# A change to a kernel

A Trainium2 kernel in Tile for eight cores. Each change is traced through the code before it is run; then its result is given, and at the end why.

## The inputs

From the reference program:

~~~python
kernel_name = 'mk_audio_tower_d1_tok_audfeat256_r4_dcadad'
~~~

The reference program's inputs, by name, type and shape, before any split over the cores:

~~~text
x: bfloat16 [32, 256, 128]
L0_tok_filt: bfloat16 [8, 128]
L0_tok_W_k: bfloat16 [1024, 64]
L0_tok_b_k: bfloat16 [64]
L0_attn_Wq: bfloat16 [64, 64]
L0_attn_bq: bfloat16 [64]
L0_attn_Wk: bfloat16 [64, 64]
L0_attn_bk: bfloat16 [64]
L0_attn_Wv: bfloat16 [64, 64]
L0_attn_bv: bfloat16 [64]
L0_attn_Wo: bfloat16 [64, 64]
L0_attn_bo: bfloat16 [64]
L0_ffn_Wg: bfloat16 [64, 8]
L0_ffn_bg: bfloat16 [8]
L0_ffn_bias: bfloat16 [8]
L0_ffn_W1: bfloat16 [8, 64, 128]
L0_ffn_b1: bfloat16 [8, 128]
L0_ffn_W2: bfloat16 [8, 128, 64]
L0_ffn_b2: bfloat16 [8, 64]
~~~

## The kernel

This version passes the check below.

~~~python
from contextlib import ExitStack
import concourse.bass as bass
import concourse.tile as tile
from concourse import mybir
from concourse.libnrt import (
    PhysicalAddress,
    get_dma_mask_from_physical,
    logical_to_physical_core_id,
)
F32 = mybir.dt.float32
BF16 = mybir.dt.bfloat16
ACT = mybir.ActivationFunctionType
ALU = mybir.AluOpType
AX = mybir.AxisListType
ENG = mybir.EngineType
R = 124
CORES = ("core_a", "core_b", "hbm")
ORDER = """
C.00.P C.01.P R.00.D BS.100.D X.11.P BA.100.D X.10.P R.01.D WT..P LV.100.A XE.10.D XE.11.A XC.100.G BS.101.D
RS.100.A C.10.P WC..A BA.101.D HN.100.D HB.0.G LV.101.A XC.101.D WF..P TP.100.P R.10.D RS.101.A C.11.P AW..D
HN.101.G HT.100.A BS.110.D BA.110.D TP.101.P VW..D R.11.A GP.00.P XC.110.G LV.110.A HT.101.D VP.00.P GS.00.A
HB.1.G BS.111.D VP.01.P RS.110.A GP.01.P VO.00.D S.00.P VO.01.A BA.111.D GS.01.A HN.110.G ST.00.P MX.00.D
LV.111.A XC.111.G TP.110.P RS.111.A S.01.P M1.0.G HT.110.D ST.01.P DG.00.G HN.111.D GP.10.P MX.01.D VP.10.P
M2.0.G TP.111.P GS.10.A SD.00.P HT.111.D S.10.P DG.01.G EX.00.A VO.10.D VP.11.P GP.11.P MX.10.D SD.01.P
VO.11.A GS.11.A PV.00.P M1.1.G ST.10.P EX.01.A RC.00.D S.11.P DG.10.G RM.00.D ST.11.P AT.00.D M2.1.G SD.10.P
MX.11.D H2.00.G PV.01.P EX.10.A RC.01.D BS.200.D DG.11.G RM.01.D BA.200.D F.2.P PV.10.P AT.01.D SD.11.P
LV.200.A XC.200.D RC.10.D RS.200.A H2.01.D EX.11.A RM.10.D HN.200.D BS.201.D AT.10.A F.2.P TP.200.P PV.11.P
BA.201.D HT.200.D LV.201.A XC.201.G RC.11.D H2.10.D Z.003.P RS.201.A RM.11.D BS.210.D Z.000.P HN.201.G U.003.A
Z.002.P BA.210.D AT.11.D TP.201.P XC.210.G LV.210.A Z.001.P H2.11.D U.000.A HT.201.D BS.211.D RS.210.A GT.0.P
U.002.A Z.011.P BA.211.D HN.210.G GL.0.D Z.010.P GM.0.D LV.211.A XC.211.G Z.012.P U.011.D U.001.A TP.210.P
DL.0.G Z.013.P RS.211.A U.010.A HT.210.D Y.00.P HN.211.G U.013.D Z.102.P GE.0.A U.012.A TP.211.P RR.0.G
Z.101.P SL.0.D HT.211.D Y.01.P WU.0.G U.102.A RQ.0.D Y.02.P CW.0.D U.101.A GT.1.P CY.01.D DC.02.G CT.0.P
Z.111.P CY.02.A Z.110.P GL.1.D CY.00.D Z.103.P CE.0.A U.111.A Y.03.P GM.1.D CB.02.P U.103.A CY.03.D CB.00.P
DL.1.G CB.01.P GE.1.A SL.1.D U.110.D Z.100.P RR.1.G OB.00.A CB.03.P WU.1.G U.100.A RQ.1.D Z.113.P OB.01.D
CW.1.G Z.112.P U.113.D SN.0.G Y.10.P U.112.A CT.1.P Y.11.P DC.12.G CY.10.D CE.1.A Y.12.P Y.13.P CY.11.D
CY.12.A CB.10.P CY.13.D CB.11.P CB.12.P OB.10.A CB.13.P OB.11.A SN.1.G
"""
def input_shard_spec():
    return {"x": (CORES, None, None)}
def kernel(tc: tile.TileContext, ins: dict, outs: list) -> None:
    nc = tc.nc
    out = outs[0]
    v, s, g, t = nc.vector, nc.scalar, nc.gpsimd, nc.tensor
    W = {k[3:]: a for k, a in ins.items() if k.startswith("L0_")}
    with (
        tc.sbuf_pool(name="cst", bufs=1) as cst,
        tc.sbuf_pool(name="wk", bufs=2) as wk,
        tc.psum_pool(name="ps", bufs=7) as ps,
        tc.psum_pool(name="pw", bufs=1) as pw,
    ):
        T = {}
        def psum(shape, name, dt=F32):
            return ps.tile(shape, dt, name=name, tag="s")
        def sb(shape, name, dt=F32, bufs=2):
            return wk.tile(shape, dt, name=name, bufs=bufs)
        def evac(eng, dst, src):
            if eng == "D":
                v.tensor_copy(dst, src)
            else:
                s.copy(dst, src)
        def half(h, key, b, make):
            if (key, h) not in T:
                T[key, h] = make()
            return T[key, h][:, 2 * b : 2 * b + 2]
        xin = cst.tile([128, 2, 2, 256], BF16, name="xin")
        filt = cst.tile([8, 128], BF16, name="filt")
        wtok = cst.tile([128, 8, 64], BF16, name="wtok")
        bkb = cst.tile([128, 64], BF16, name="bkb")
        wqb = cst.tile([64, 65], BF16, name="wqb")
        wkb = cst.tile([64, 65], BF16, name="wkb")
        wvb = cst.tile([64, 65], BF16, name="wvb")
        wo = cst.tile([64, 64], BF16, name="wo")
        woT = cst.tile([64, 64], BF16, name="woT")
        bob = cst.tile([128, 64], BF16, name="bob")
        ident = cst.tile([128, 128], BF16, name="ident")
        oinv = cst.tile([128, 128], BF16, name="oinv")
        ones = cst.tile([128, 128], BF16, name="ones")
        zero = cst.tile([128, 512], BF16, name="zero")
        eps = cst.tile([128, 1], F32, name="eps")
        xT = [cst.tile([128, 2, 2, 132], BF16, name=f"xT{h}") for h in range(2)]
        hna = [cst.tile([128, 4, 128], BF16, name=f"hna{i}") for i in range(4)]
        cpad = [cst.tile([128, 128], BF16, name=f"cpad{i}") for i in range(2)]
        aw = cst.tile([128, 128], BF16, name="aw")
        vow = cst.tile([128, 67], BF16, name="vow")
        w1 = cst.tile([128, 8, 128], BF16, name="w1")
        w2 = cst.tile([128, 8, 64], BF16, name="w2")
        wg = cst.tile([128, 8], BF16, name="wg")
        b2 = cst.tile([128, 4, 64], BF16, name="b2")
        hda = cst.tile([128, 16, 4 * R + 4], BF16, name="hda")
        tie = cst.tile([1, 8], BF16, name="tie")
        wp = cst.tile([128, 8, 64], BF16, name="wp")
        def keep_warm(n):
            warm = pw.tile([128, 512], F32, name="warm")
            for _ in range(n):
                t.matmul(warm[:], ones[:], zero[:], start=True, stop=True)
        def xpose(h, b):
            T["xp", h, b] = xp = psum([128, 2, 128], "xp", BF16)
            for c in range(2):
                t.transpose(xp[:, c, :], xin[:, h, b, c * 128 : c * 128 + 128], ident[:])
        def X_(h, b, e):
            xpose(h, b)
        def XE(h, b, e):
            evac(e, xT[h][:, b, :, 0:128], T["xp", h, b][:])
        def scale_filter(a, b):
            v.tensor_tensor(
                wp[:, a:b], wtok[:, a:b], T["fT"][:, a:b].unsqueeze(2).broadcast_to([128, b - a, 64]), op=ALU.mult
            )
        def C(h, b, e):
            hp = T["hp", h, b] = psum([128, 2, 64], "hp")
            for f in range(8):
                for c in range(2):
                    m = (c + f) // 2
                    t.matmul(
                        hp[:, c, :], xT[h][:, b, (c + f) % 2, m : m + 128], wp[:, f, :],
                        start=(f, c) == (0, 0), stop=False,
                    )
            t.matmul(hp[:], oinv[:], bkb[:].unsqueeze(1).broadcast_to([128, 2, 64]), start=False, stop=True)
        def R_(h, b, e):
            h1 = half(h, "h1", b, lambda: sb([128, 4, 64], f"h1{h}"))
            if e == "D":
                v.tensor_scalar(h1, T["hp", h, b][:], 0.0, None, op0=ALU.max)
            else:
                s.activation(h1, T["hp", h, b][:], ACT.Relu)
        def WT(e):
            T["woT"] = psum([64, 64], "woT_ps", BF16)
            t.transpose(T["woT"][:], wo[:], ident[0:64, 0:64])
        def WC(e):
            evac(e, woT[:], T["woT"][:])
        def WF(e):
            T["wps"] = wps = psum([65, 130], "wps")
            t.matmul(wps[:, 0:64], wqb[:], wkb[:, 0:64], start=True, stop=True)
            t.matmul(wps[:, 64:128], wvb[:], woT[:], start=True, stop=True)
            t.matmul(wps[:, 128:129], wqb[:], ident[0:64, 0:1], start=True, stop=True)
            t.matmul(wps[:, 129:130], wkb[:], ident[0:64, 0:1], start=True, stop=True)
        def AW(e):
            evac(e, aw[0:65, 0:64], T["wps"][:, 0:64])
        def VW(e):
            evac(e, vow[0:65, 0:64], T["wps"][:, 64:128])
            evac(e, vow[0:65, 65:67], T["wps"][:, 128:130])
        def BS(l, h, b, e):
            src = T[f"h{l}", h]
            T["st", l, h, b] = st = sb([128, 2, 6], f"st{h}", bufs=4)
            for k in range(2):
                v.bn_stats(st[:, k, :], src[:, 2 * b + k, :])
        def BA(l, h, b, e):
            T["mv", l, h, b] = mv = sb([128, 2, 2], f"mv{h}", bufs=4)
            for k in range(2):
                v.bn_aggr(mv[:, k, :], T["st", l, h, b][:, k, :])
        def XC(l, h, b, e):
            T["xc", l, h, b] = xc = sb([128, 2, 64], f"xc{h}", bufs=4)
            (v if e == "D" else g).tensor_tensor(
                xc[:], T[f"h{l}", h][:, 2 * b : 2 * b + 2],
                T["mv", l, h, b][:, :, 0:1].broadcast_to([128, 2, 64]), op=ALU.subtract,
            )
        def LV(l, h, b, e):
            T["lv", l, h, b] = lv = sb([128, 2], f"lv{h}", bufs=4)
            s.activation(lv[:], T["mv", l, h, b][:, :, 1], ACT.Ln, bias=eps[:])
        def RS(l, h, b, e):
            T["rstd", l, h, b] = rstd = sb([128, 2, 1], f"rstd{h}", bufs=4)
            s.activation(rstd[:, :, 0], T["lv", l, h, b][:], ACT.Exp, scale=-0.5)
        def HN(l, h, b, e):
            (v if e == "D" else g).tensor_tensor(
                hna[2 * l - 2 + h][:, 2 * b : 2 * b + 2, 0:64], T["xc", l, h, b][:],
                T["rstd", l, h, b][:].broadcast_to([128, 2, 64]), op=ALU.mult,
            )
        def TP(l, h, b, e):
            T["tp", l, h, b] = tp = psum([128, 2, 128], "tp", BF16)
            for k in range(2):
                t.transpose(tp[:, k, :], hna[2 * l - 2 + h][:, 2 * b + k, :], ident[:])
        def HT(l, h, b, e):
            hT = half(h, f"hT{l}", b, lambda: sb([128, 4, 128], f"hT{h}", BF16))
            evac(e, hT, T["tp", l, h, b][:])
        def HB(h, e):
            T["hb", h] = hb = sb([128, 4, 64], f"hb{h}")
            (v if e == "D" else g).tensor_tensor(
                hb[:], T["h1", h][:], bob[:].unsqueeze(1).broadcast_to([128, 4, 64]), op=ALU.add
            )
        def GP(h, b, e):
            T["gp", h, b] = gp = psum([128, 2, 128], "gp")
            t.matmul(gp[:], aw[:], T["hT1", h][:, 2 * b : 2 * b + 2, :], start=True, stop=True)
        def GS(h, b, e):
            gs = half(h, "gs", b, lambda: sb([128, 4, 128], f"gs{h}", BF16))
            evac(e, gs, T["gp", h, b][:])
        def VP(h, b, e):
            T["vp", h, b] = vp = psum([128, 2, 67], "vp")
            for k in range(2):
                t.matmul(vp[:, k, :], T["hT1", h][:, 2 * b + k, :], vow[:], start=True, stop=True)
        def VO(h, b, e):
            vo = half(h, "vo", b, lambda: sb([128, 4, 67], f"vo{h}", BF16))
            evac(e, vo, T["vp", h, b][:])
        def M1(h, e):
            T["ne", h] = ne = sb([128, 4, 2], f"ne{h}")
            g.tensor_scalar(ne[:], T["vo", h][:, :, 65:67], 0.0, None, op0=ALU.is_equal)
        def M2(h, e):
            T["nz", h] = nz = sb([128, 4], f"nz{h}")
            g.tensor_tensor(nz[:], T["ne", h][:, :, 0], T["ne", h][:, :, 1], op=ALU.add)
        def S_(h, b, e):
            hT, gs = T["hT1", h], T["gs", h]
            T["sp", h, b] = sp = psum([128, 2, 2, 128], "sp")
            for c in range(2):
                t.matmul(sp[:, c], gs[:, 2 * b + c, :], hT[:, 2 * b : 2 * b + 2, :], start=True, stop=True)
        def MX(h, b, e):
            T["nm", h, b] = nm = sb([128, 2, 1], f"nm{h}")
            v.tensor_reduce(nm[:], T["sp", h, b][:, :, :, 0:R], axis=AX.XY, op=ALU.max, negate=True)
        def DG(h, b, e):
            T["dg", h, b] = dg = sb([128, 2, 128], f"dg{h}", BF16)
            g.affine_select(
                out=dg[:], in_=T["nm", h, b][:].broadcast_to([128, 2, 128]), compare_op=ALU.is_equal,
                fill=0.0, base=0, pattern=[[0, 2], [-1, 128]], channel_multiplier=1,
            )
        def ST(h, b, e):
            hT, gs = T["hT1", h], T["gs", h]
            T["st", h, b] = st = psum([128, 2, 256], "stp")
            for c in range(2):
                t.matmul(st[:, c], hT[:, 2 * b + c, :], gs[:, 2 * b : 2 * b + 2, :], start=c == 0, stop=False)
        def SD(h, b, e):
            d = T["dg", h, b][:].rearrange("p c m -> p (c m)").unsqueeze(1).broadcast_to([128, 2, 256])
            t.matmul(T["st", h, b][:], ones[:], d, start=False, stop=True)
        def EX(h, b, e):
            T["pb", h, b] = pb = sb([128, 2, 256], f"pb{h}", BF16)
            s.activation(pb[:], T["st", h, b][:], ACT.Exp, scale=0.125)
        def PV(h, b, e):
            T["po", h, b] = po = psum([128, 2, 65], "po")
            vo, pb = T["vo", h], T["pb", h, b]
            for c in range(2):
                for cc in range(2):
                    t.matmul(
                        po[:, c, :], pb[0:R, cc, c * 128 : c * 128 + 128], vo[0:R, 2 * b + cc, 0:65],
                        start=cc == 0, stop=cc == 1,
                    )
        def RC(h, b, e):
            T["rs", h, b] = rs = sb([128, 2, 1], f"rs{h}")
            v.reciprocal(rs[:], T["po", h, b][:, :, 64:65])
        def RM(h, b, e):
            T["rm", h, b] = rm = sb([128, 2, 1], f"rm{h}")
            v.scalar_tensor_tensor(
                rm[:, :, 0], T["nz", h][:, 2 * b : 2 * b + 2], 0.0, T["rs", h, b][:, :, 0],
                op0=ALU.is_equal, op1=ALU.mult,
            )
        def AT(h, b, e):
            T["at", h, b] = at = sb([128, 2, 64], f"at{h}")
            po, rm = T["po", h, b], T["rm", h, b]
            if e == "D":
                v.tensor_tensor(at[:], po[:, :, 0:64], rm[:].broadcast_to([128, 2, 64]), op=ALU.mult)
            else:
                for c in range(2):
                    s.activation(at[:, c], po[:, c, 0:64], ACT.Copy, scale=rm[:, c])
        def H2(h, b, e):
            h2 = half(h, "h2", b, lambda: sb([128, 4, 64], f"h2{h}", BF16))
            (v if e == "D" else g).tensor_tensor(h2, T["at", h, b][:], T["hb", h][:, 2 * b : 2 * b + 2], op=ALU.add)
        def GT(h, e):
            T["gt", h] = gt = psum([128, 4, 8], "gate")
            for k in range(4):
                t.matmul(gt[:, k, :], T["hT2", h][:, k, :], wg[:], start=True, stop=True)
        def GL(h, e):
            T["gl", h] = gl = sb([128, 4, 8], f"gl{h}")
            evac(e, gl[:], T["gt", h][:])
        def GM(h, e):
            T["m8", h] = m8 = sb([128, 4, 8], f"m8{h}")
            for k in range(4):
                v.max(m8[:, k, :], T["gt", h][:, k, :])
        def DL(h, e):
            gl, m8 = T["gl", h], T["m8", h]
            T["dl", h] = dl = sb([128, 4, 9], f"dl{h}")
            w = v if e == "D" else g
            w.tensor_tensor(dl[:, :, 8], m8[:, :, 1], m8[:, :, 0], op=ALU.subtract)
            w.tensor_tensor(dl[:, :, 0:8], gl[:], m8[:, :, 0:1].broadcast_to([128, 4, 8]), op=ALU.subtract)
        def SL(h, e):
            gl, m8 = T["gl", h], T["m8", h]
            T["sl", h] = sl = sb([128, 4, 8], f"sl{h}")
            m2 = m8[:, :, 1:2].broadcast_to([128, 4, 8])
            if e == "D":
                v.tensor_tensor(sl[:], gl[:], m2, op=ALU.is_ge)
            else:
                g.tensor_tensor(sl[:], gl[:], m2, op=ALU.subtract)
                g.tensor_scalar(sl[:], sl[:], 0.0, None, op0=ALU.is_ge)
        def GE(h, e):
            T["ex", h] = ex = sb([128, 4, 9], f"ex{h}")
            s.activation(ex[:], T["dl", h][:], ACT.Exp)
        def RR(h, e):
            T["rr", h] = rr = sb([128, 4, 1], f"rr{h}")
            (v if e == "D" else g).tensor_scalar(rr[:], T["ex", h][:, :, 8:9], 1.0, None, op0=ALU.add)
        def WU(h, e):
            T["wu", h] = wu = sb([128, 4, 8], f"wu{h}")
            (v if e == "D" else g).tensor_tensor(wu[:], T["ex", h][:, :, 0:8], T["sl", h][:], op=ALU.mult)
        def RQ(h, e):
            v.reciprocal(T["rr", h][:], T["rr", h][:])
        def CW(h, e):
            T["cw", h] = cw = cpad[h][:, 0:32].rearrange("p (k e) -> p k e", k=4)
            (v if e == "D" else g).tensor_tensor(cw, T["wu", h][:], T["rr", h][:].broadcast_to([128, 4, 8]), op=ALU.mult)
        def CT(h, e):
            T["ctp", h] = ctp = psum([128, 128], "ctp", BF16)
            t.transpose(ctp[:], cpad[h][:], ident[:])
        def CE(h, e):
            T["ct", h] = ct = sb([128, 128], f"ct{h}", BF16)
            evac(e, ct[:], T["ctp", h][:])
        def Z_(h, b, p, e):
            T["z", h, b, p] = z = psum([128, 2, 2, R], "z")
            for i in range(2):
                t.matmul(z[:, i], w1[:, 2 * p + i, :], T["hT2", h][:, 2 * b : 2 * b + 2, 0:R], start=True, stop=True)
        def U_(h, b, p, e):
            T["hd", h, b, p] = hd = hda[:, 8 * h + 4 * b + p]
            if e == "D":
                v.tensor_scalar(hd[:, 0 : 4 * R], T["z", h, b, p][:].rearrange("p x c r -> p (x c r)"), 0.0, None, op0=ALU.max)
            else:
                s.activation(hd[:, 0 : 4 * R], T["z", h, b, p][:].rearrange("p x c r -> p (x c r)"), ACT.Relu)
        def Y_(h, k, e):
            T["y", h, k] = y = psum([128, 8, 64], "y")
            b, c = divmod(k, 2)
            for x in range(8):
                i = (x % 2 * 2 + c) * R
                t.matmul(
                    y[:, x, :], T["hd", h, b, x // 2][:, i : i + 128], w2[:, x, :],
                    start=True, stop=True,
                )
        def DC(h, k, e):
            T["dc", h, k] = dc = sb([128, 8, 128], f"dc{h}", BF16, bufs=4)
            g.affine_select(
                out=dc[:], in_=T["cw", h][:, k, :].unsqueeze(2).broadcast_to([128, 8, 128]),
                compare_op=ALU.is_equal, fill=0.0, base=0, pattern=[[0, 8], [-1, 128]], channel_multiplier=1,
            )
        def CY(h, k, e):
            T["cy", h, k] = cy = sb([128, 8, 64], f"cy{h}", BF16, bufs=4)
            if e == "A":
                s.copy(cy[:], T["y", h, k][:])
            else:
                v.tensor_tensor(
                    cy[:], T["y", h, k][:], T["cw", h][:, k, :].unsqueeze(2).broadcast_to([128, 8, 64]), op=ALU.mult
                )
        def CB(h, k, e):
            b, c = divmod(k, 2)
            if c == 0:
                T["fp", h, b] = psum([128, 2, 64], "fp")
                t.matmul(T["fp", h, b][:], ident[:], T["h2", h][:, k : k + 2, :], start=True, stop=False)
                t.matmul(T["fp", h, b][:], T["ct", h][:], b2[:, k : k + 2, :], start=False, stop=False)
            for x in range(8):
                lhs = T["dc", h, k][:, x, :] if ("dc", h, k) in T else ident[:]
                t.matmul(T["fp", h, b][:, c, :], lhs, T["cy", h, k][:, x, :], start=False, stop=c == 1 and x == 7)
        def OB(h, b, e):
            ob = half(h, "ob", b, lambda: cst.tile([128, 4, 64], BF16, name=f"ob{h}"))
            evac(e, ob, T["fp", h, b][:])
        def SN(h, e):
            pieces = [p for p in [(0, 0), (0, 1), (1, 0), (1, 1)] if p[0] == h]
            ov = out[:, :, :].rearrange("(r h b) (p c) d -> h p r b (c d)", h=2, b=2, c=2)[h]
            of = out[:, :, :].rearrange("(r b) l d -> r (b l d)", b=4)
            ob = T["ob", h]
            B1 = 248 * 64
            for arm in tc.SwitchCoreId([ENG.Pool, ENG.SP]):
                r = arm.logical % 8
                if r:
                    dst = logical_to_physical_core_id(arm.logical - r, arm.node_id_4, trn_type="TRN2")
                    pd = PhysicalAddress.from_phys(dst, node_id=arm.node_id_4)
                    mask = get_dma_mask_from_physical(arm.pa.phys, dst)
                    for _, b in pieces:
                        i = 2 * h + b
                        cc.remote_dma(
                            land[i][r - 1].rearrange("(p e) -> p e", p=R) if h else land[i][:, r - 1],
                            ob[0:R, 2 * b : 2 * b + 2].rearrange("p c d -> p (c d)"),
                            remote_sem=cc.sems[i], pid=pd.pnc, routing_id=pd.rid, dma_engine_mask=mask,
                        )
                else:
                    cc.wait_entry_barrier(synchronizes=land[2 * h : 2 * h + 2])
                    tot = 0
                    for q in range(1, 8):
                        src = logical_to_physical_core_id(arm.logical + q, arm.node_id_4, trn_type="TRN2")
                        tot += bin(get_dma_mask_from_physical(src, arm.pa.phys)).count("1")
                    for n, (_, b) in enumerate(pieces):
                        i = 2 * h + b
                        if n == 0:
                            nc.sync.dma_start(out=ov[:, 0], in_=ob[0:R].rearrange("p (b c) d -> p b (c d)", c=2))
                        cc.wait_inc(cc.sems[i], tot, acquire=[land[i]])
                        o = of[1:8, i * B1 : i * B1 + B1]
                        if h:
                            pat = "r (p e) -> r p e"
                            nc.sync.dma_start(out=o.rearrange(pat, p=16), in_=land[i].rearrange(pat, p=16))
                        else:
                            nc.sync.dma_start(out=o.rearrange("r (p e) -> p r e", p=R), in_=land[i])
        def F(n, e):
            keep_warm(n)
        STEP = dict(
            C=C, X=X_, XE=XE, R=R_, WT=WT, WC=WC, WF=WF, AW=AW, VW=VW, BS=BS, BA=BA, XC=XC, LV=LV, RS=RS, HN=HN, TP=TP, HT=HT,
            HB=HB, GP=GP, GS=GS, VP=VP, VO=VO, M1=M1, M2=M2, S=S_, MX=MX, DG=DG, ST=ST, SD=SD, EX=EX, PV=PV,
            RC=RC, RM=RM, AT=AT, H2=H2, GT=GT, GL=GL, GM=GM, DL=DL, SL=SL, GE=GE, RR=RR, WU=WU, RQ=RQ, CW=CW,
            CT=CT, CE=CE, Z=Z_, U=U_, Y=Y_, DC=DC, CY=CY, CB=CB, OB=OB, SN=SN, F=F,
        )
        land = [cst.tile([R, 7, 128], BF16, name=f"land{i}")[:] for i in range(2)]
        land += [nc.dram_tensor(f"land{i}", [7, 248 * 64], BF16).ap() for i in range(2, 4)]
        with ExitStack() as stack:
            stack.enter_context(tc.manual_schedule(engines={ENG.PE, ENG.DVE, ENG.Activation, ENG.Pool, ENG.SP}))
            xv = ins["x"][:, :, :].rearrange("(h b) (p c) d -> h p b (c d)", h=2, c=2)
            wkv = W["tok_W_k"][:, :].rearrange("(f d) k -> d f k", f=8)
            nc.sync.dma_start(out=xin[:, 0], in_=xv[0])
            nc.gpsimd.dma_start(out=filt[:], in_=W["tok_filt"][:, :])
            nc.sync.dma_start(out=wtok[:, 0:4], in_=wkv[:, 0:4])
            nc.gpsimd.dma_start(out=bkb[:], in_=W["tok_b_k"][:].unsqueeze(0).broadcast_to([128, 64]))
            nc.sync.dma_start(out=wtok[:, 4:8], in_=wkv[:, 4:8])
            nc.sync.dma_start(out=xin[:, 1], in_=xv[1])
            s.preload_act_table_set("natural_log_exp_and_others")
            v.memset(ones[:], 1.0)
            v.memset(zero[:], 0.0)
            g.affine_select(
                out=ident[:], in_=ones[:], compare_op=ALU.is_equal, fill=0.0, base=0,
                pattern=[[-1, 128]], channel_multiplier=1,
            )
            gather = tc.collective(replica_groups=[list(range(8))], shared_outs=land, sems=4)
            cc = stack.enter_context(gather)
            for wt, b in ((wqb, "bq"), (wkb, "bk"), (wvb, "bv")):
                nc.gpsimd.dma_start(out=wt[:, 64:65], in_=W["attn_" + b][:].unsqueeze(1))
            for a in hna[2:4]:
                g.memset(a[:, :, 64:67], 1.0)
                g.memset(a[:, :, 67:128], 0.0)
            g.memset(w1[64:128], 0.0)
            for wt, w in ((wo, "Wo"), (wqb, "Wq"), (wkb, "Wk"), (wvb, "Wv")):
                nc.sync.dma_start(out=wt[:, 0:64], in_=W["attn_" + w][:, :])
            keep_warm(4)
            v.memset(oinv[:], 1.0 / 128.0)
            v.memset(eps[:], 1e-5)
            for a in xT:
                v.memset(a[:, :, :, 128:132], 0.0)
            v.memset(wg[:], 0.0)
            for e in range(8):
                v.memset(tie[:, e : e + 1], -e * 2.0**-20)
            v.memset(aw[:], 0.0)
            v.memset(vow[:], 0.0)
            for a in hna[0:2]:
                v.memset(a[:, :, 64:67], 1.0)
                v.memset(a[:, :, 67:128], 0.0)
            v.tensor_copy(vow[0:65, 64:65], ident[0:65, 64:65])
            v.memset(hda[:, :, 4 * R :], 0.0)
            v.memset(b2[:], 0.0)
            for a in cpad:
                v.memset(a[:, 32:128], 0.0)
            xpose(0, 0)
            T["fT"] = psum([128, 8], "fT_ps", BF16)
            t.transpose(T["fT"][:], filt[:], ident[0:8, 0:8])
            xpose(0, 1)
            XE(0, 0, "A")
            XE(0, 1, "A")
            scale_filter(0, 2)
            scale_filter(2, 4)
            scale_filter(4, 6)
            scale_filter(6, 8)
            pw_tile = pw.tile([128, 512], F32, name="warm")
            t.matmul(pw_tile[:, 0:256], ones[:], zero[:, 0:256], start=True, stop=True)
            nc.sync.dma_start(out=bob[:], in_=W["attn_bo"][:].unsqueeze(0).broadcast_to([128, 64]))
            nc.sync.dma_start(out=wg[0:64], in_=W["ffn_Wg"][:, :])
            nc.sync.dma_start(out=w1[0:64], in_=W["ffn_W1"][:, :, :].rearrange("e d h -> d e h"))
            nc.sync.dma_start(out=w1[64:65], in_=W["ffn_b1"][:, :].unsqueeze(0))
            nc.sync.dma_start(out=w2[:], in_=W["ffn_W2"][:, :, :].rearrange("e h d -> h e d"))
            nc.sync.dma_start(out=wg[64:65], in_=W["ffn_bg"][:].unsqueeze(0))
            nc.sync.dma_start(out=wg[65:66], in_=W["ffn_bias"][:].unsqueeze(0))
            nc.sync.dma_start(out=wg[66:67], in_=tie[:])
            for k in range(4):
                nc.sync.dma_start(out=b2[8 * k : 8 * k + 8, k, :], in_=W["ffn_b2"][:, :])
            for name in ORDER.split():
                step, args, eng = name.split(".")
                STEP[step](*(int(c) for c in args), eng)
~~~

## The check

Each version is built for the chip and then run in the instruction-level simulator with its race detector on. The run must end, and the outputs must be finite and agree with the reference within bounds. A version can fail by a data race, a semaphore race, a deadlock, NaN or inf, wrong values, a read of memory that it has not written, or a refusal by the build. The simulator fills memory that was never written with NaN and refuses most reads of bytes that still belong to an earlier tile. Tile gives a tile its slot at its first write; tiles of one tag take their slots in the order in which the code first writes them, while other ready work may be reordered; a deadlock over slots is found when the kernel is built.

## Change 1, to the kernel above

~~~diff
--- before.py
+++ after.py
@@ -154,10 +154,10 @@
             )
         def LV(l, h, b, e):
             T["lv", l, h, b] = lv = sb([128, 2], f"lv{h}", bufs=4)
-            s.activation(lv[:], T["mv", l, h, b][:, :, 1], ACT.Ln, bias=eps[:])
+            (g if l == 1 else v).tensor_scalar(lv[:], T["mv", l, h, b][:, :, 1], 1e-5, -0.5, op0=ALU.add, op1=ALU.pow)
         def RS(l, h, b, e):
             T["rstd", l, h, b] = rstd = sb([128, 2, 1], f"rstd{h}", bufs=4)
-            s.activation(rstd[:, :, 0], T["lv", l, h, b][:], ACT.Exp, scale=-0.5)
+            s.copy(rstd[:, :, 0], T["lv", l, h, b][:])
         def HN(l, h, b, e):
             (v if e == "D" else g).tensor_tensor(
                 hna[2 * l - 2 + h][:, 2 * b : 2 * b + 2, 0:64], T["xc", l, h, b][:],
~~~

### Trace

1. The diff in order. Hunk line one: `LV` loses `s.activation(lv[:], ..., ACT.Ln, bias=eps[:])` and gains `tensor_scalar(lv[:], mv[:, :, 1], 1e-5, -0.5, op0=ALU.add, op1=ALU.pow)`, on Pool when `l == 1` and on DVE when `l == 2`. Hunk line two: `RS` loses `ACT.Exp` with `scale=-0.5` and gains `s.copy(rstd[:, :, 0], lv[:])`. Buffers touched are `mv{h}`, `lv{h}` and `rstd{h}`, each with `bufs=4`. No PSUM bank, explicit semaphore or shape changes, and `eps` loses its reader.

2. Is the arithmetic the same? Before: lv = ln(var + 1e-5), with eps added as the activation's bias, then rstd = exp(-0.5 * lv) = (var + 1e-5)^-0.5. After: op0 gives var + 1e-5, op1 raises it to -0.5, and the copy moves the result. A sample value var = 1 gives about 0.999995 on both paths. At var = 0 the result is about 316, finite. `bn_aggr` supplies a variance in column 1, so the base stays positive and pow yields no NaN. The `exp` table's ULP error disappears, so any difference is tiny.

3. Do shapes agree? `mv` is [128, 2, 2], so `mv[:, :, 1]` is [128, 2] with a step of two floats; `lv` is [128, 2]; `rstd[:, :, 0]` is [128, 2] over a [128, 2, 1] tile. All partitions start at 0 and all are fp32. Every element of `rstd` is written before HN broadcasts it.

4. Are the operands legal for their engines? The Trainium skill's PSUM page bars GpSimd from PSUM; `mv` and `lv` come from `sb(...)`, hence SBUF. The two scalars are immediates, like the 0.0 in the `g.tensor_scalar` of `M1`. The DVE form has one SBUF tensor input, so no pair of inputs in different quadrants arises. As for `ALU.pow` itself on Pool and on DVE, the Trainium skill does not say; add-then-pow with two immediates is an ordinary two-op tensor_scalar form, and no printed line rejects it. This remains a residual build risk.

5. Cross-engine ordering for layer 1, first trip: `BA.100.D` writes `mv` on DVE, `LV.100.A` now reads it on Pool, and `RS.100.A` reads `lv` on Activation. The tiles are tracked, so a wait is generated on each edge: DVE to Pool, then Pool to Activation. For layer 2, `BA.200.D` then `LV.200` are both on DVE. Does the missing engine crossing leave a stale read? The DVE drain alone is not a fence, but the access on `mv` is a tracked RAW dependency and gets its semaphore from Tile. No `tile_critical` surrounds it.

6. Could manual order deadlock? Pool neighbours of the first new instruction are the start-up memsets before `LV.100` and `XC.100.G` after. `LV.100` waits only for `BA.100`, earlier in `ORDER`. A middle trip: `LV.101` follows `HB.0.G`, which needs both `R.00.D` and `R.01.D`, both earlier. The last of layer 1, `LV.111`, sits after `MX.00.D` and `HN.110.G`; HN.110 needs `RS.110.A`, which needs `LV.110`, and all stand earlier. Layer 2 on DVE: `LV.211` follows `GM.0.D` and needs `BA.211.D`, earlier again. Every producer precedes its consumer in one program order, so the queues form no cycle.

7. Slot reuse: each tag `lv0` sees 100, 101, 200, 201, four allocations over four slots; `lv1` likewise. `mv` and `rstd` have the same counts. No slot is ever recycled within these tags, so the changed writer cannot overrun an old reader.

8. The unused argument `e`: ORDER still says `A` for LV, and `LV` ignored it before too. Pool and DVE both appear in the `manual_schedule` engines. `eps` is written by `v.memset(eps[:], 1e-5)` and now read by nothing, which leaves no unwritten read.

9. Activation tables: `Ln` is gone, while EX and GE keep `Exp`, which the preloaded `natural_log_exp_and_others` holds. Copy appears in every set as filler, so `s.copy` needs no other set.

10. Weighing: the riskiest new access is the Pool read of `mv` that DVE wrote, closed by the tracked tile from `sb([128, 2, 2], f"mv{h}", bufs=4)` and the in-order `BA.100.D` before `LV.100.A`. Values match by step 2. What remains is acceptance of pow on the two engines, with no printed evidence against it. The forecast is a pass.

Verdict before the run: it passes the check (chance of passing: 77 in 100).

### Result

The version was refused by the build.

~~~text
AssertionError: tensor_scalar on nc.gpsimd: op0=add and op1=pow must each be one of bypass, add, subtract, mult, max, min, is_equal, is_gt, is_ge, is_le, is_lt, the Pool engine's TENSOR_SCALAR op set (neuron-cc: NCC_IXCG966 "Instruction engine check failed (Pool)"; a bit-vector op pair is a Vector-engine-only form there, NCC_IBIR766). not_equal and the bit-vector ops run on nc.vector.tensor_scalar; divide, pow, mod and abs_max on neither engine's tensor_scalar
~~~

## Why change 1 failed

Another version passed the same check. Against the failing version:

~~~diff
--- before.py
+++ after.py
@@ -154,10 +154,10 @@
             )
         def LV(l, h, b, e):
             T["lv", l, h, b] = lv = sb([128, 2], f"lv{h}", bufs=4)
-            (g if l == 1 else v).tensor_scalar(lv[:], T["mv", l, h, b][:, :, 1], 1e-5, -0.5, op0=ALU.add, op1=ALU.pow)
+            s.activation(lv[:], T["mv", l, h, b][:, :, 1], ACT.Ln, bias=eps[:])
         def RS(l, h, b, e):
             T["rstd", l, h, b] = rstd = sb([128, 2, 1], f"rstd{h}", bufs=4)
-            s.copy(rstd[:, :, 0], T["lv", l, h, b][:])
+            s.activation(rstd[:, :, 0], T["lv", l, h, b][:], ACT.Exp, scale=-0.5)
         def HN(l, h, b, e):
             (v if e == "D" else g).tensor_tensor(
                 hna[2 * l - 2 + h][:, 2 * b : 2 * b + 2, 0:64], T["xc", l, h, b][:],
@@ -371,7 +371,7 @@
                         cc.wait_inc(cc.sems[i], tot, acquire=[land[i]])
                         o = of[1:8, i * B1 : i * B1 + B1]
                         if h:
-                            pat = "r (p e) -> r p e"
+                            pat = "r (p e) -> p r e"
                             nc.sync.dma_start(out=o.rearrange(pat, p=16), in_=land[i].rearrange(pat, p=16))
                         else:
                             nc.sync.dma_start(out=o.rearrange("r (p e) -> p r e", p=R), in_=land[i])
~~~

The rule comes from the message: on `nc.gpsimd`, both ops of a `tensor_scalar` must be in Pool's set (bypass, add, subtract, mult, max, min and the ordering and equality compares), and `pow` is in neither Pool's set nor the Vector engine's ("divide, pow, mod and abs_max on neither engine's tensor_scalar").

The line that breaks it is `(g if l == 1 else v).tensor_scalar(lv[:], ..., 1e-5, -0.5, op0=ALU.add, op1=ALU.pow)`. The kernel emits the names in `ORDER` one by one; the first LV among them is `LV.100.A`. There `l` is 1, so the receiver is `g`, and the builder's assertion on op0=add, op1=pow stops the build. `add` alone would be accepted; `pow` is the offender. The later LV steps with `l` equal to 2 would go to `v` and, by the same message, meet a refusal there too (not run).

The repair's `LV` and `RS` lines cure it: the power -0.5 is again formed on ScalarE as `ACT.Ln` with `bias=eps[:]`, then `ACT.Exp` with `scale=-0.5`, and no `pow` remains.

On a chip. The build refuses this version, so no program exists and nothing reaches a chip.

The trace in hindsight. Step 4 went wrong. It left open whether `ALU.pow` is legal on Pool or DVE, then leaned on "no printed line rejects it", treating the lack of a rule as leave. Its likeness to `M1` was only in the immediates: `M1` uses `ALU.is_equal`, a different op. Step 10 carried this on by naming the read of `mv` as the riskiest access, when the new op was.

The printed code gave a hint, not proof: every `tensor_scalar` in it uses `max`, `is_equal`, `is_ge` or `add`, while the power is taken through `Ln` and `Exp` on ScalarE. The exact op set is a rule of the builder, which the message states.

The waits that step 5 relies on were not put to the test, because the build stopped at the first LV instruction. The arithmetic of step 2, the order of step 6 and the four allocations per tag in step 7 recount correctly.

To carry over. When a change moves arithmetic into `tensor_scalar` with a new ALU op, check that op against the op set of each engine the call can select: here `pow` is accepted on neither Pool nor the Vector engine, however sound its value.
